# A change to a kernel

A Trainium2 kernel in raw Bass for eight cores. Each change is traced through the code before it is run; then its result is given, and at the end why.

## The inputs

The reference program's inputs, by name, type and shape, before any split over the cores:

~~~text
x: float32 [4, 512, 512]
ctx_1024: float32 [4, 512, 256]
L0_xattn_in_proj_w: float32 [512, 256]
L0_xattn_conv_w: float32 [512, 4]
L0_xattn_conv_b: float32 [512]
L0_xattn_x_proj_w: float32 [48, 512]
L0_xattn_dt_proj_w: float32 [512, 16]
L0_xattn_dt_proj_b: float32 [512]
L0_xattn_A_log: float32 [512, 16]
L0_xattn_D: float32 [512]
L0_ffn_lut: float32 [16]
L0_ffn_gate_idx: int32 [1376, 512]
L0_ffn_up_idx: int32 [1376, 512]
L0_ffn_down_idx: int32 [512, 1376]
~~~

## The kernel

This version passes the check below. Parts that the changes do not touch are left out, as marked.

~~~python
from contextlib import ExitStack
import concourse.bass as bass
import concourse.mybir as mybir
ALU = mybir.AluOpType
ACT = mybir.ActivationFunctionType
AX = mybir.AxisListType
F32 = mybir.dt.float32
F16 = mybir.dt.float16
I32 = mybir.dt.int32
I16 = mybir.dt.int16
P = 128
EPS = 1e-5
INTER = 1376
CORES = 8
def mamba_ffn(nc, ctx_t, x_gate, x_own, win_t, conv_w, conv_b, xproj_t, dt_t, dt_b, a_log, d_skip, lut_rep, shape_c,
              idx_gu, idx_dn, out):
    DM, L = ctx_t.shape
    DI = win_t.shape[1]
    DS = a_log.shape[1]
    DR = dt_t.shape[0]
    KC = conv_w.shape[1]
    NX = xproj_t.shape[1]
    TO, HID = x_own.shape
    ET, KM, TT, ST = DI // P, DM // P, TO // P, HID // P
    OWN = L - TO
    NLUT = 16
    NPAIR = NLUT // 2
    HALF = P // 2
    KG = HID // HALF
    JT = -(-INTER // P)
    NH = 2 * JT
    JD = 5
    NS = NH + JD
    TREE = JT - JD
    GRP = 2
    NGRP = DS // GRP
    DEC_RING = 3
    FAR, EVEN = 2, 6
    HSLOTS = 4
    YSLOTS = 3
    RING = 4
    ACT_LINES = (5, 3, 1, 6, 2, 4, 0)
    LINES = len(ACT_LINES)
    PLANES = NLUT // 2
    def rows(j):
        return min(P, INTER - j * P)
    def width(s):
        return KG * rows(s // 2) if s < NH else 2 * HID
    def gu_col(s):
        return sum(width(t) for t in range(s))
    def units(s):
        return [(c, min(512, width(s) - c)) for c in range(0, width(s), 512)]
    def unit_no(s):
        return sum(len(units(t)) for t in range(s))
    b_d = nc.dram_tensor("b_scratch", [DS, L], F32, kind="Internal").ap()
    ctx = ExitStack()
    with ctx:
        def sem(name):
            return ctx.enter_context(nc.semaphore(name))
        def sb(name, shape, dt=F32, stack=ctx):
            return stack.enter_context(nc.sbuf_tensor(name, shape, dt))
        bank = [ctx.enter_context(nc.psum_tensor(f"bank{i}", [P, 512], F32)) for i in range(8)]
# ... lines 63 to 66 left out
        x1 = sb("x1", [P, TT, HID])
        gz = sb("gz", [P, TT, DI])
        acc_d = sb("acc_d", [P, TT, DI])
        z_t = sb("z_t", [P, TT, DI])
        ct = sb("ct", [P, TT, DS])
# ... lines 72 to 77 left out
        ident, stripe = consts[:, 0:P], consts[:, P:2 * P]
# ... lines 79 to 81 left out
        lut_half, lut_all = lut_s[:, 0:NLUT // 2], lut_s[:, NLUT // 2:]
        lut_d = sb("lut_d", [P, NPAIR])
# ... lines 84 to 87 left out
        sc = sb("sc", [P, 8])
        out_scale, tanh_scale = sc[:, 0:1], sc[:, 1:2]
        half = sb("half", [P, ST])
        neg_ident = sb("neg_ident", [P, P], F16)
        stats = sb("stats", [P, ST, 6])
        mv = sb("mv", [P, ST, 2])
        zsc = sb("zsc", [P, 4, ST])
        stats2 = sb("stats2", [P, TT, 6])
        mv2 = sb("mv2", [P, TT, 2])
        nsc = sb("nsc", [P, 4, TT])
        zn = x1[:].rearrange("p a (b t) -> p (a b) t", t=TO)
        z_tanh = z_t[:].rearrange("p a (b t) -> p (a b) t", t=TO)
        with ExitStack() as before:
# ... lines 101 to 121 left out
        wd_hi, wd_lo = wd[:, :, 0, :], wd[:, :, 1, :]
        pair = sb("pair", [P, 2, NPAIR, HID])
        bit0 = sb("bit0", [P, 2, HID], I16)
        bits = sb("bits", [P, 3, HID], I16)
# ... lines 126 to 130 left out
        xn = sb("xn", [P, TT, KG, 2, HALF])
        xt_hi = sb("xt_hi", [P, KG, TO], F16)
        xt_lo = sb("xt_lo", [P, KG, TO], F16)
        g_tanh = sb("g_tanh", [P, RING, TO])
        q_gate = sb("q_gate", [P, RING, TO])
        h_hi = sb("h_hi", [P, JT, TO], F16)
        sb("under_planes", [P, PLANES * KG * P - TT * HID * 2 - KG * TO - 2 * RING * TO - JT * TO // 2])
        out_sb = sb("out_sb", [P, TT, HID])
        h_lo = sb("h_lo", [P, JT, TO], F16)
        names = """warm_ready cw_loaded cb_loaded vec_loaded consts_loaded lut_loaded xg_loaded proj_loaded
# ... lines 141 to 143 left out
            lnt_ready delta_ready du_ready ctt_ready ct_ready ud_ready ud_copied zstat zpow zn_ready ztanh_ready
            gz_ready gzt_ready gz_copied b_stored idx_cast planes_ready unit_ready unit_copied db_done dec_done scan_done
            ht_ready yp_ready y_even y_odd merged accd_done x1_ready fin_stat npow xn_ready xnt_ready xhi_ready
            xsub_ready xlo_ready negi_ready
            bit0_ready masks_ready pairs_act line_seven picked level wdhi_ready wdlo_ready gu_ready tanh_ready q_ready
            hs_ready hhi_ready hlo_ready dn_ready out_ready out_stored""".split()
        S = {name: sem(name) for name in names}
        idx_loaded = [sem(f"idx_loaded{i}") for i in range(2)]
        in_loaded = [sem(f"in_loaded{k}") for k in range(KM)]
# ... lines 153 to 155 left out
        DEC_BANK = (0, 1, 2)
        CONV_BANK = (7, 3, 4, 5)
        CONV_PE = 2
        XP_ORDER = (2, 0, 3, 1)
        U_ORDER = (2, 3, 0, 1)
        V_COUNT = {2: 1, 3: 2, 0: 4, 1: 6}
        WARM = 9
        GU_BANK = (7, 0, 1, 2)
        OUT_BANK = (3, 4)
        TURN_BANK = (3, 4)
        DECAY_BANK = (5, 6, 7)
        IN_SCAN = 2
        SCAN_STEPS = [min(NS, IN_SCAN + (n * (NS - IN_SCAN)) // (DS - 1)) for n in range(DS + 1)]
        assert SCAN_STEPS[DS] == NS
        GATES = ((), (0,), (1, 2), (3, 4), (5, 6), (7, 8), (9,), (10,))
        assert TREE == 6 and [j for g in GATES for j in g] == list(range(JT))
        def idx_count(s):
            return sum(16 if t < NH else 32 for t in range(s % 2, s + 1, 2))
        def decay_bank(n, et):
            return bank[DECAY_BANK[(n * ET + et) % DEC_RING]]
        @block.sync
        def _(sp):
            def load_idx(s):
                if s >= 2:
                    sp.wait_ge(S["idx_cast"], s - 1)
                if s < NH:
                    w = width(s)
                    sp.dma_start(idx_in[:, s % 2, 0:w], idx_gu[:, gu_col(s):gu_col(s) + w])\
                        .then_inc(idx_loaded[s % 2], 16)
                else:
                    j = s - NH
                    for side in range(2):
                        sp.dma_start(idx_in[side * HALF:(side + 1) * HALF, s % 2, :].rearrange("p (a h) -> p a h", a=2),
                                     idx_dn[:, j * HID:(j + 1) * HID].rearrange("(a p) h -> p a h", a=2))\
                            .then_inc(idx_loaded[s % 2], 16)
            for k in range(KM):
                sp.dma_start(ctx_sb[:, k, :], ctx_t[k * P:(k + 1) * P, :]).then_inc(in_loaded[k], 16)
                sp.dma_start(win_sb[:, k, :], win_t[k * P:(k + 1) * P, :]).then_inc(in_loaded[k], 16)
            sp.dma_start(xproj_sb[:], xproj_t.rearrange("(t p) k -> p t k", p=P)).then_inc(S["proj_loaded"], 16)
            sp.dma_start(dt_sb[:], dt_t).then_inc(S["proj_loaded"], 16)
            sp.wait_ge(in_loaded[KM - 1], 32)
            sp.dma_start(xg_sb[:], x_gate.rearrange("(s p) h -> p s h", p=P)).then_inc(S["xg_loaded"], 16)
            load_idx(0)
            load_idx(1)
            load_idx(2)
            sp.wait_ge(S["xdbl_copied"], 1)
            sp.dma_start(b_d, xdbl[DR:DR + DS, :]).then_inc(S["b_stored"], 16)
            sp.wait_ge(S["b_stored"], 16)
            sp.wait_ge(S["xp_ready"], ET)
            for g in range(NGRP):
                if g >= 2:
                    for s in range(SCAN_STEPS[(g - 2) * GRP], SCAN_STEPS[(g - 1) * GRP]):
                        if s + 2 < NS:
                            load_idx(s + 2)
                    sp.wait_ge(S["db_done"], (g - 1) * GRP)
                sp.dma_start(b_rows[:, g % 2], b_d[g * GRP:(g + 1) * GRP, :].partition_broadcast(P))\
                    .then_inc(b_loaded[g % 2], 16)
                if g == 1:
                    load_idx(3)
            for s in range(SCAN_STEPS[DS - 2 * GRP], NS - 2):
                load_idx(s + 2)
            sp.wait_ge(S["idx_cast"], NS)
            sp.dma_start(out_sb[:], x_own.rearrange("(c p) h -> p c h", p=P)).then_inc(S["x_loaded"], 16)
            for tt in range(TT):
                sp.wait_ge(S["out_ready"], tt + 1)
                sp.dma_start(out[tt * P:(tt + 1) * P, :], out_sb[:, tt, :]).then_inc(S["out_stored"], 16)
            sp.wait_ge(S["out_stored"], TT * 16)
        @block.gpsimd
        def _(pool):
            pool.memset(half[:], -0.5).then_inc(S["half_ready"], 1)
            for et in range(ET):
                pool.memset(xpad[:, et, 0:KC - 1], 0.0).then_inc(S["pad_zero"], 1)
# ... lines 228 to 232 left out
            pool.tensor_scalar(xproj_sb[:], xproj_sb[:], 0.5, 1.0, ALU.mult, ALU.mult).then_inc(S["proj_half"], 1)
            pool.wait_ge(S["vec_loaded"], 48)
            pool.tensor_scalar(d_half, vec[:, 2, :], 0.5, 1.0, ALU.mult, ALU.mult).then_inc(S["halves_ready"], 1)
            pool.tensor_scalar(neg_ident[:], ident, -1.0, 1.0, ALU.mult, ALU.mult).then_inc(S["negi_ready"], 1)
            pool.wait_ge(S["zstat"], ST + 3)
            pool.wait_ge(S["half_ready"], 1)
            pool.tensor_tensor(zsc[:, 2, :], zsc[:, 0, :], half[:], ALU.pow).then_inc(S["zpow"], 1)
            pool.wait_ge(S["zpow"], 1)
            pool.tensor_scalar(zsc[:, 3, :], zsc[:, 2, :], 0.5, 1.0, ALU.mult, ALU.mult).then_inc(S["zpow"], 1)
            pool.wait_ge(S["zpow"], 2)
            for st in range(ST):
                pool.tensor_scalar(zn[:, st, :], xg_sb[:, st, 0:TO], zsc[:, 1, st:st + 1], zsc[:, 3, st:st + 1],
                                   ALU.add, ALU.mult).then_inc(S["zn_ready"], 1)
            pool.dma_start(idx_d[:], idx_dn[:, JD * HID:].rearrange("p (j h) -> p j h", j=TREE)).then_inc(S["idxd_loaded"], 16)
            def state(n):
# ... lines 248 to 259 left out
            def add(n):
                pool.wait_ge(S["yp_ready"], (n + 1) * TT)
                if n == 0:
                    pool.wait_ge(S["ud_copied"], TT)
                if n % 2 == 0:
                    if n >= 2:
                        pool.wait_ge(S["y_even"], 16 * (n // 2))
                    pool.dma_start(acc_d[:], y_part[:, n % YSLOTS], accum_op=ALU.add).then_inc(S["y_even"], 16)
                else:
                    if n >= 5:
                        pool.wait_ge(S["y_odd"], 16 * ((n - 3) // 2))
                    pool.dma_start(z_t[:], y_part[:, n % YSLOTS], accum_op=ALU.add).then_inc(S["y_odd"], 16)
            def merge():
                pool.wait_ge(S["yp_ready"], (DS - 1) * TT)
                pool.wait_ge(S["planes_ready"], PLANES * NS)
                pool.wait_ge(S["y_odd"], 16 * (DS // 2 - 2))
                pool.tensor_tensor(z_t[:], z_t[:], y_part[:, (DS - 2) % YSLOTS], ALU.add).then_inc(S["merged"], 1)
                pool.wait_ge(S["merged"], 1)
                pool.wait_ge(S["y_even"], 16 * (DS // 2 - 1))
                pool.tensor_tensor(acc_d[:], acc_d[:], z_t[:], ALU.add).then_inc(S["merged"], 1)
            for n in range(1, DS):
                if n == DS - 1:
                    add(n - 2)
                state(n)
                if 2 <= n < DS - 1 and n != 3:
                    add(n - 2)
            merge()
            pool.wait_ge(S["fin_stat"], 4)
            pool.tensor_tensor(nsc[:, 2, :], nsc[:, 0, :], half[:, 0:TT], ALU.pow).then_inc(S["npow"], 1)
            pool.wait_ge(S["npow"], 1)
            pool.tensor_scalar(nsc[:, 3, :], nsc[:, 2, :], 256.0, 1.0, ALU.mult, ALU.mult).then_inc(S["npow"], 1)
        @block.scalar
        def _(act):
            act.dma_start(cw[:], conv_w.rearrange("(t p) k -> p t k", p=P)).then_inc(S["cw_loaded"], 16)
# ... lines 294 to 302 left out
            def copy_units(s):
                for i, (c, w) in enumerate(units(s)):
                    k = unit_no(s) + i
                    act.wait_ge(S["unit_ready"], k + 1)
                    if s < NH:
                        act.copy(w_gu[:, gu_col(s) + c:gu_col(s) + c + w], bank[DEC_BANK[k % 3]][:, 0:w])\
                            .then_inc(S["unit_copied"], 1)
                    else:
                        r = slice(i * HALF, (i + 1) * HALF)
                        act.copy(wd_hi[r, s - NH, :], bank[DEC_BANK[k % 3]][0:HALF, :])
                        act.copy(wd_lo[r, s - NH, :], bank[DEC_BANK[k % 3]][HALF:P, :]).then_inc(S["unit_copied"], 1)
            def cast(s):
                act.wait_ge(idx_loaded[s % 2], idx_count(s))
                if s >= 2:
                    act.wait_ge(S["planes_ready"], (s - 1) * PLANES)
                w = width(s)
                act.activation(idx_s[:, s % 2, 0:w], idx_in[:, s % 2, 0:w], ACT.Identity, bias=below)\
                    .then_inc(S["idx_cast"], 1)
            def decay(r):
                n, et = r // ET, r % ET
                if r >= DEC_RING:
                    act.wait_ge(S["scan_done"], r - DEC_RING + 1)
                if n == 0:
                    act.wait_ge(S["delta_ready"], et + 1)
                act.activation(decay_bank(n, et)[:], delta[:, et, :], ACT.Exp,
                               scale=neg_a[:, et, n:n + 1]).then_inc(S["dec_done"], 1)
# ... lines 329 to 397 left out
            for n in range(DS):
# ... lines 399 to 403 left out
                if n == 1:
                    for tt in range(TT):
                        act.wait_ge(S["gzt_ready"], tt + 1)
                        act.copy(gz[:, tt, :], bank[TURN_BANK[tt]][:]).then_inc(S["gz_copied"], 1)
                if n:
                    for s in range(SCAN_STEPS[n - 1], SCAN_STEPS[n]):
                        copy_units(s)
                        if s + 2 < NS:
                            cast(s + 2)
                if n + 1 < DS:
                    for r in range((n + 1) * ET, (n + 1) * ET + DEC_RING):
                        decay(r)
                    weigh(n)
            def lines(j):
                act.wait_ge(S["bit0_ready"], j + 1)
                if j < 2:
                    act.wait_ge(S["ht_ready"], (DS - 2 + 2 * j) * TT)
                for k in ACT_LINES:
                    if j >= 2 and k == 6:
                        act.wait_ge(S["picked"], 2 * (j - 1))
                    if j >= 2 and k == 4:
                        act.wait_ge(S["level"], j - 1)
                    if j >= 2 and k == 0:
                        act.wait_ge(S["wdlo_ready"], j - 1)
                    act.activation(pair[:, j % 2, k, :], bit0[:, j % 2, :], ACT.Identity, scale=lut_d[:, k:k + 1],
                                   bias=lut_all[:, 2 * k:2 * k + 1]).then_inc(S["pairs_act"], 1)
            def high_down(j):
                act.wait_ge(S["level"], j + 1)
                if j == 0:
                    act.wait_ge(S["scan_done"], DS * ET)
                    act.wait_ge(S["merged"], 2)
                act.copy(wd_hi[:, JD + j, :], pair[:, j % 2, 0, :]).then_inc(S["wdhi_ready"], 1)
            def gate(j):
                r = rows(j)
                act.wait_ge(S["gu_ready"], j + 1)
                if j >= RING:
                    act.wait_ge(S["q_ready"], j - RING + 1)
                act.activation(g_tanh[0:r, j % RING, :], bank[GU_BANK[j % 4]][0:r, 0:TO], ACT.Tanh,
                               scale=tanh_scale[0:r, :]).then_inc(S["tanh_ready"], 1)
            def high_h(j):
                r = rows(j)
                act.wait_ge(S["hs_ready"], j + 1)
                act.copy(h_hi[0:r, j, :], q_gate[0:r, j % RING, :]).then_inc(S["hhi_ready"], 1)
            lines(0)
            lines(1)
            for g in range(KG // 2):
                act.wait_ge(S["xnt_ready"], g + 1)
                act.copy(xt_hi[:, 2 * g:2 * g + 2, :], bank[3 + g][:].rearrange("p (a t) -> p a t", t=TO))\
                    .then_inc(S["xhi_ready"], 1)
            for g in range(KG // 2):
                act.wait_ge(S["xsub_ready"], g + 1)
                act.copy(xt_lo[:, 2 * g:2 * g + 2, :], bank[3 + g][:].rearrange("p (a t) -> p a t", t=TO))\
                    .then_inc(S["xlo_ready"], 1)
            for j in range(TREE):
                for i in GATES[j]:
                    gate(i)
                high_down(j)
                if j:
                    for i in GATES[j - 1]:
                        high_h(i)
                if j + 2 < TREE:
                    lines(j + 2)
            for j in range(TREE, TREE + 2):
                for i in GATES[j]:
                    gate(i)
                for i in GATES[j - 1]:
                    high_h(i)
            high_h(JT - 1)
        @block.vector
        def _(dve):
            dve.memset(warm[:], 0.0).then_inc(S["warm_ready"], 1)
# ... lines 475 to 516 left out
            def take(i):
                et = U_ORDER[i]
                dve.wait_ge(S["vh_ready"], V_COUNT[et])
                dve.scalar_tensor_tensor(u_sb[:, et, :], v_tanh[:, et, :], 1.0, delta[:, et, :],
                                         ALU.add, ALU.mult).then_inc(S["u_ready"], 1)
# ... lines 522 to 587 left out
            def scans(n):
                dve.wait_ge(S["db_done"], n + 1)
                for et in range(ET):
                    dve.wait_ge(S["dec_done"], n * ET + et + 1)
                    dve.tensor_tensor_scan(h[:, n % HSLOTS, et, :], decay_bank(n, et)[:],
                                           h[:, n % HSLOTS, et, :], 0.0, ALU.mult, ALU.add).then_inc(S["scan_done"], 1)
            def last_output(n):
                dve.wait_ge(S["merged"], 2)
                dve.wait_ge(S["ct_ready"], 1)
                for tt in range(TT):
                    dve.wait_ge(S["ht_ready"], n * TT + tt + 1)
                    dve.scalar_tensor_tensor(acc_d[:, tt, :], bank[TURN_BANK[tt]][:], ct[:, tt, n:n + 1],
                                             acc_d[:, tt, :], ALU.mult, ALU.add).then_inc(S["accd_done"], 1)
            for n in range(DS):
                scans(n)
                if n == 0:
                    dve.wait_ge(S["ztanh_ready"], 1)
                    dve.scalar_tensor_tensor(zn, z_tanh, 1.0, zn, ALU.add, ALU.mult).then_inc(S["gz_ready"], 1)
                for s in range(SCAN_STEPS[n], SCAN_STEPS[n + 1]):
                    planes(s)
            def lowest_bit(j):
                if j == 0:
                    dve.wait_ge(S["idxd_loaded"], 16)
                    dve.wait_ge(S["db_done"], DS)
                if j >= 2:
                    dve.wait_ge(S["pairs_act"], (j - 1) * LINES)
                dve.tensor_scalar(bit0[:, j % 2, :], idx_d[:, j, :], 1, None, ALU.bitwise_and)\
                    .then_inc(S["bit0_ready"], 1)
            def line_seven(j):
                dve.wait_ge(S["bit0_ready"], j + 1)
                if j < 2:
                    dve.wait_ge(S["ht_ready"], (DS - 2 + 2 * j) * TT)
                else:
                    dve.wait_ge(S["picked"], 2 * (j - 2) + 1)
                dve.tensor_scalar(pair[:, j % 2, NPAIR - 1, :], bit0[:, j % 2, :], lut_d[:, NPAIR - 1:NPAIR],
                                  lut_all[:, NLUT - 2:NLUT - 1], ALU.mult, ALU.add).then_inc(S["line_seven"], 1)
            def low_down(j):
                dve.wait_ge(S["wdhi_ready"], j + 1)
                dve.tensor_tensor(wd_lo[:, JD + j, :], pair[:, j % 2, 0, :], wd_hi[:, JD + j, :], ALU.subtract)\
                    .then_inc(S["wdlo_ready"], 1)
            def mask(j, i):
                if j >= 1:
                    if i < 2:
                        dve.wait_ge(S["picked"], 2 * (j - 1) + i + 1)
                    else:
                        dve.wait_ge(S["level"], j)
                dve.tensor_scalar(bits[:, i, :], idx_d[:, j, :], 2 << i, None, ALU.bitwise_and)\
                    .then_inc(S["masks_ready"], 1)
            def select(j):
                dve.wait_ge(S["pairs_act"], (j + 1) * LINES)
                dve.wait_ge(S["line_seven"], j + 1)
                for i, inc in ((0, S["picked"]), (1, S["picked"]), (2, S["level"])):
                    k = NPAIR >> (i + 1)
                    dst = pair[:, j % 2].rearrange("p (k two r) w -> p k two r w", two=2, r=1 << i)
                    dve.wait_ge(S["masks_ready"], 3 * j + i + 1)
                    if i:
                        dve.wait_ge(S["picked"], 2 * j + i)
                    dve.copy_predicated(dst[:, :, 0, 0, :], bits[:, i:i + 1, :].to_broadcast([P, k, HID]),
                                        dst[:, :, 1, 0, :]).then_inc(inc, 1)
                    if i == 0 and j + 2 < TREE:
                        lowest_bit(j + 2)
                        line_seven(j + 2)
                    if i and j + 1 < TREE:
                        mask(j + 1, i - 1)
            def gate(j):
                r = rows(j)
                dve.wait_ge(S["tanh_ready"], j + 1)
                if j >= RING:
                    dve.wait_ge(S["hlo_ready"], j - RING + 1)
                dve.scalar_tensor_tensor(q_gate[0:r, j % RING, :], g_tanh[0:r, j % RING, :], 1.0,
                                         bank[GU_BANK[j % 4]][0:r, 0:TO], ALU.add, ALU.mult).then_inc(S["q_ready"], 1)
                dve.wait_ge(S["q_ready"], j + 1)
                dve.scalar_tensor_tensor(q_gate[0:r, j % RING, :], bank[GU_BANK[j % 4]][0:r, TO:2 * TO], 2.0 ** -42,
                                         q_gate[0:r, j % RING, :], ALU.mult, ALU.mult).then_inc(S["hs_ready"], 1)
            def low_h(j):
                r = rows(j)
                dve.wait_ge(S["hhi_ready"], j + 1)
                dve.tensor_tensor(h_lo[0:r, j, :], q_gate[0:r, j % RING, :], h_hi[0:r, j, :], ALU.subtract)\
                    .then_inc(S["hlo_ready"], 1)
            lowest_bit(0)
            line_seven(0)
            last_output(DS - 1)
            lowest_bit(1)
            line_seven(1)
            dve.wait_ge(S["accd_done"], TT)
            dve.wait_ge(S["gzt_ready"], TT)
            dve.wait_ge(S["gz_copied"], TT)
            for tt in range(TT):
                dve.tensor_tensor(x1[:, tt], acc_d[:, tt], gz[:, tt], ALU.mult).then_inc(S["x1_ready"], 1)
            dve.wait_ge(S["x_loaded"], 16)
            for tt in range(TT):
                dve.wait_ge(S["x1_ready"], TT + tt)
                dve.tensor_tensor(x1[:, tt], x1[:, tt], out_sb[:, tt], ALU.add).then_inc(S["x1_ready"], 1)
                if tt == 0:
                    for i in range(3):
                        mask(0, i)
                dve.wait_ge(S["x1_ready"], TT + tt + 1)
                m = dve.bn_stats(stats2[:, tt, :], x1[:, tt, :])
            m.then_inc(S["fin_stat"], 1)
            dve.wait_ge(S["fin_stat"], 1)
            for tt in range(TT):
                m = dve.bn_aggr(mv2[:, tt, :], stats2[:, tt, :])
            m.then_inc(S["fin_stat"], 1)
            dve.wait_ge(S["fin_stat"], 2)
            dve.tensor_scalar(nsc[:, 0, :], mv2[:, :, 1], EPS, None, ALU.add).then_inc(S["fin_stat"], 1)
            dve.tensor_scalar(nsc[:, 1, :], mv2[:, :, 0], -1.0, None, ALU.mult).then_inc(S["fin_stat"], 1)
            dve.wait_ge(S["npow"], 2)
            dve.wait_ge(S["unit_ready"], unit_no(NS))
            for tt in range(TT):
                dve.tensor_scalar(xn[:, tt], x1[:, tt].rearrange("p (g w) -> p g w", w=HALF).unsqueeze(2)
                                  .broadcast_to([P, KG, 2, HALF]), nsc[:, 1, tt:tt + 1], nsc[:, 3, tt:tt + 1],
                                  ALU.add, ALU.mult).then_inc(S["xn_ready"], 1)
            select(0)
            mask(1, 2)
            low_down(0)
            for j in range(1, TREE):
                select(j)
                for i in GATES[j]:
                    gate(i)
                if j + 1 < TREE:
                    mask(j + 1, 2)
                low_down(j)
                for i in GATES[j - 1]:
                    low_h(i)
            for j in range(TREE, TREE + 2):
                for i in GATES[j]:
                    gate(i)
                for i in GATES[j - 1]:
                    low_h(i)
            low_h(JT - 1)
            for tt in range(TT):
                dve.wait_ge(S["dn_ready"], tt + 1)
                dve.scalar_tensor_tensor(out_sb[:, tt, :], bank[OUT_BANK[tt]][:], out_scale, x1[:, tt, :],
                                         ALU.mult, ALU.add).then_inc(S["out_ready"], 1)
        @block.tensor
        def _(pe):
# ... lines 724 to 782 left out
            def turn_gate(tt):
                pe.wait_ge(S["gz_ready"], 1)
                pe.wait_ge(S["yp_ready"], tt + 1)
                for st in range(ST):
                    m = pe.transpose(bank[TURN_BANK[tt]][:, st * P:(st + 1) * P], zn[:, st, tt * P:(tt + 1) * P], ident)
                m.then_inc(S["gzt_ready"], 1)
# ... lines 789 to 802 left out
            for n in range(DS):
# ... lines 804 to 806 left out
                if n == 0:
                    for tt in range(TT):
                        turn_gate(tt)
            pe.wait_ge(S["accd_done"], TT)
            pe.wait_ge(S["xn_ready"], TT)
            for g in range(KG // 2):
                for i in range(2 * TT):
                    a, tt = i // TT, i % TT
                    m = pe.matmul(bank[3 + g][:, i * P:(i + 1) * P],
                                  xn[:, tt, 2 * g + a].rearrange("p two w -> p (two w)"), ident, is_transpose=True,
                                  start=(i == 0), stop=(i == 2 * TT - 1))
                m.then_inc(S["xnt_ready"], 1)
            pe.wait_ge(S["negi_ready"], 1)
            for g in range(KG // 2):
                pe.wait_ge(S["xhi_ready"], g + 1)
                pe.matmul(bank[3 + g][:], neg_ident[:], xt_hi[:, 2 * g:2 * g + 2, :].rearrange("p a t -> p (a t)"),
                          start=False, stop=True, skip_group_check=True).then_inc(S["xsub_ready"], 1)
            def gate_up(j):
                r = rows(j)
                if j == 0:
                    pe.wait_ge(S["unit_copied"], unit_no(NS))
                if j >= 4:
                    pe.wait_ge(S["hs_ready"], j - 3)
                for part in range(2):
                    c0 = gu_col(2 * j + part)
                    for g in range(KG):
                        if j == 0 and part == 0:
                            pe.wait_ge(S["xlo_ready"], g // 2 + 1)
                        for i, v in enumerate((xt_hi, xt_lo)):
                            m = pe.matmul(bank[GU_BANK[j % 4]][0:r, part * TO:(part + 1) * TO],
                                          w_gu[:, c0 + g * r:c0 + (g + 1) * r], v[:, g, :],
                                          start=(g == 0 and i == 0), stop=(g == KG - 1 and i == 1))
                m.then_inc(S["gu_ready"], 1)
            def down(j):
                r = rows(j)
                pe.wait_ge(S["hlo_ready"], j + 1)
                if j >= JD:
                    pe.wait_ge(S["wdlo_ready"], j - JD + 1)
                if j == 0:
                    pe.wait_ge(S["xlo_ready"], KG // 2)
                for tt in range(TT):
                    toks = slice(tt * P, (tt + 1) * P)
                    for i, (v, w) in enumerate(((h_hi, wd_hi), (h_lo, wd_hi), (h_hi, wd_lo))):
                        m = pe.matmul(bank[OUT_BANK[tt]][:], v[0:r, j, toks], w[0:r, j, :],
                                      start=(j == 0 and i == 0), stop=(j == JT - 1 and i == 2))
                    if j == JT - 1:
                        m.then_inc(S["dn_ready"], 1)
            for j in range(JT):
                gate_up(j)
                if j >= 4:
                    down(j - 4)
            for j in range(JT - 4, JT):
                down(j)
def build(nc, shapes):
    args = [nc.dram_tensor(f"in_{k}", shape, dt, kind="ExternalInput").ap() for k, shape, dt in shapes]
    out = nc.dram_tensor("out_0", [256, 512], F32, kind="ExternalOutput").ap()
    mamba_ffn(nc, *args, out)
def kernel(x, ctx_1024, L0_xattn_in_proj_w, L0_xattn_conv_w, L0_xattn_conv_b, L0_xattn_x_proj_w,
# ... lines 865 to 869 left out
    part, half = 128, 64
    def lay(a):
        return np.ascontiguousarray(np.asarray(a))
# ... lines 873 to 875 left out
    gate, up, down = lay(L0_ffn_gate_idx), lay(L0_ffn_up_idx), lay(L0_ffn_down_idx)
# ... lines 877 to 890 left out
    lut_rep = lay(np.concatenate([np.concatenate([np.tile(lut[:nl], (half, 1)), np.tile(lut[nl:], (half, 1))], axis=0),
                                  np.tile(lut, (part, 1))], axis=1))
# ... lines 893 to 910 left out
        cols = np.concatenate([np.arange(h * own, (h + 1) * own), np.arange((1 - h) * own, (2 - h) * own)])
# ... lines 912 to 925 left out
~~~

## The check

Each version is built for the chip and then run in the instruction-level simulator with its race detector on. The run must end, and the outputs must be finite and agree with the reference within bounds. A version can fail by a data race, a semaphore race, a deadlock, NaN or inf, wrong values, a read of memory that it has not written, or a refusal by the build. The simulator fills memory that was never written with NaN and refuses most reads of bytes that still belong to an earlier tile.

## Change 1, to the kernel above

~~~diff
--- before.py
+++ after.py
@@ -88,13 +88,12 @@
         sc = sb("sc", [P, 8])
         out_scale, tanh_scale = sc[:, 0:1], sc[:, 1:2]
         half = sb("half", [P, ST])
-        neg_ident = sb("neg_ident", [P, P], F16)
         stats = sb("stats", [P, ST, 6])
         mv = sb("mv", [P, ST, 2])
         zsc = sb("zsc", [P, 4, ST])
         stats2 = sb("stats2", [P, TT, 6])
         mv2 = sb("mv2", [P, TT, 2])
-        nsc = sb("nsc", [P, 4, TT])
+        nsc = sb("nsc", [P, 3, TT])
         zn = x1[:].rearrange("p a (b t) -> p (a b) t", t=TO)
         z_tanh = z_t[:].rearrange("p a (b t) -> p (a b) t", t=TO)
         with ExitStack() as before:
@@ -144,9 +143,9 @@
             lnt_ready delta_ready du_ready ctt_ready ct_ready ud_ready ud_copied zstat zpow zn_ready ztanh_ready
             gz_ready gzt_ready gz_copied b_stored idx_cast planes_ready unit_ready unit_copied db_done dec_done scan_done
             ht_ready yp_ready y_even y_odd merged accd_done x1_ready fin_stat npow xn_ready xnt_ready xhi_ready
-            xsub_ready xlo_ready negi_ready
+            xlo_ready
             bit0_ready masks_ready pairs_act line_seven picked level wdhi_ready wdlo_ready gu_ready tanh_ready q_ready
-            hs_ready hhi_ready hlo_ready dn_ready out_ready out_stored""".split()
+            hs_ready hhi_ready hlo_ready last_low dn_ready out_ready out_stored""".split()
         S = {name: sem(name) for name in names}
         idx_loaded = [sem(f"idx_loaded{i}") for i in range(2)]
         in_loaded = [sem(f"in_loaded{k}") for k in range(KM)]
@@ -167,8 +166,10 @@
         IN_SCAN = 2
         SCAN_STEPS = [min(NS, IN_SCAN + (n * (NS - IN_SCAN)) // (DS - 1)) for n in range(DS + 1)]
         assert SCAN_STEPS[DS] == NS
-        GATES = ((), (0,), (1, 2), (3, 4), (5, 6), (7, 8), (9,), (10,))
-        assert TREE == 6 and [j for g in GATES for j in g] == list(range(JT))
+        GATES = ((0,), (1, 2), (3, 4), (5,), (6, 7), (8, 9), (10,))
+        assert len(GATES) == TREE + 1 and [j for g in GATES for j in g] == list(range(JT))
+        def early(n):
+            return max(0, SCAN_STEPS[n + 1] - SCAN_STEPS[n] - 1)
         def idx_count(s):
             return sum(16 if t < NH else 32 for t in range(s % 2, s + 1, 2))
         def decay_bank(n, et):
@@ -216,10 +217,13 @@
                 load_idx(s + 2)
             sp.wait_ge(S["idx_cast"], NS)
             sp.dma_start(out_sb[:], x_own.rearrange("(c p) h -> p c h", p=P)).then_inc(S["x_loaded"], 16)
-            for tt in range(TT):
-                sp.wait_ge(S["out_ready"], tt + 1)
-                sp.dma_start(out[tt * P:(tt + 1) * P, :], out_sb[:, tt, :]).then_inc(S["out_stored"], 16)
-            sp.wait_ge(S["out_stored"], TT * 16)
+            sp.wait_ge(S["out_ready"], 2)
+            sp.dma_start(out[0:P, :], out_sb[:, 0, :]).then_inc(S["out_stored"], 16)
+            for c in range(2):
+                cols = slice(c * (HID // 2), (c + 1) * (HID // 2))
+                sp.wait_ge(S["out_ready"], 3 + c)
+                sp.dma_start(out[P:TO, cols], out_sb[:, 1, cols]).then_inc(S["out_stored"], 16)
+            sp.wait_ge(S["out_stored"], 3 * 16)
         @block.gpsimd
         def _(pool):
             pool.memset(half[:], -0.5).then_inc(S["half_ready"], 1)
@@ -233,7 +237,6 @@
             pool.tensor_scalar(xproj_sb[:], xproj_sb[:], 0.5, 1.0, ALU.mult, ALU.mult).then_inc(S["proj_half"], 1)
             pool.wait_ge(S["vec_loaded"], 48)
             pool.tensor_scalar(d_half, vec[:, 2, :], 0.5, 1.0, ALU.mult, ALU.mult).then_inc(S["halves_ready"], 1)
-            pool.tensor_scalar(neg_ident[:], ident, -1.0, 1.0, ALU.mult, ALU.mult).then_inc(S["negi_ready"], 1)
             pool.wait_ge(S["zstat"], ST + 3)
             pool.wait_ge(S["half_ready"], 1)
             pool.tensor_tensor(zsc[:, 2, :], zsc[:, 0, :], half[:], ALU.pow).then_inc(S["zpow"], 1)
@@ -284,10 +287,23 @@
                 if 2 <= n < DS - 1 and n != 3:
                     add(n - 2)
             merge()
-            pool.wait_ge(S["fin_stat"], 4)
-            pool.tensor_tensor(nsc[:, 2, :], nsc[:, 0, :], half[:, 0:TT], ALU.pow).then_inc(S["npow"], 1)
-            pool.wait_ge(S["npow"], 1)
-            pool.tensor_scalar(nsc[:, 3, :], nsc[:, 2, :], 256.0, 1.0, ALU.mult, ALU.mult).then_inc(S["npow"], 1)
+            for tt in range(TT):
+                pool.wait_ge(S["fin_stat"], 6 * tt + 6)
+                pool.tensor_tensor(nsc[:, 2, tt:tt + 1], nsc[:, 0, tt:tt + 1], half[:, tt:tt + 1], ALU.pow)\
+                    .then_inc(S["npow"], 1)
+            def low_down(j):
+                pool.wait_ge(S["wdhi_ready"], j + 1)
+                pool.tensor_tensor(wd_lo[:, JD + j, :], pair[:, j % 2, 0, :], wd_hi[:, JD + j, :], ALU.subtract)\
+                    .then_inc(S["wdlo_ready"], 1)
+            def low_h(j):
+                r = rows(j)
+                pool.wait_ge(S["hhi_ready"], j + 1)
+                pool.tensor_tensor(h_lo[0:r, j, :], q_gate[0:r, j % RING, :], h_hi[0:r, j, :], ALU.subtract)\
+                    .then_inc(S["hlo_ready"], 1)
+            for j in range(TREE):
+                low_down(j)
+                for i in GATES[j]:
+                    low_h(i)
         @block.scalar
         def _(act):
             act.dma_start(cw[:], conv_w.rearrange("(t p) k -> p t k", p=P)).then_inc(S["cw_loaded"], 16)
@@ -406,7 +422,7 @@
                         act.wait_ge(S["gzt_ready"], tt + 1)
                         act.copy(gz[:, tt, :], bank[TURN_BANK[tt]][:]).then_inc(S["gz_copied"], 1)
                 if n:
-                    for s in range(SCAN_STEPS[n - 1], SCAN_STEPS[n]):
+                    for s in range(SCAN_STEPS[n - 1] + early(n - 1), SCAN_STEPS[n]):
                         copy_units(s)
                         if s + 2 < NS:
                             cast(s + 2)
@@ -414,19 +430,19 @@
                     for r in range((n + 1) * ET, (n + 1) * ET + DEC_RING):
                         decay(r)
                     weigh(n)
-            def lines(j):
-                act.wait_ge(S["bit0_ready"], j + 1)
-                if j < 2:
-                    act.wait_ge(S["ht_ready"], (DS - 2 + 2 * j) * TT)
-                for k in ACT_LINES:
-                    if j >= 2 and k == 6:
-                        act.wait_ge(S["picked"], 2 * (j - 1))
-                    if j >= 2 and k == 4:
-                        act.wait_ge(S["level"], j - 1)
-                    if j >= 2 and k == 0:
-                        act.wait_ge(S["wdlo_ready"], j - 1)
-                    act.activation(pair[:, j % 2, k, :], bit0[:, j % 2, :], ACT.Identity, scale=lut_d[:, k:k + 1],
-                                   bias=lut_all[:, 2 * k:2 * k + 1]).then_inc(S["pairs_act"], 1)
+                    for s in range(SCAN_STEPS[n], SCAN_STEPS[n] + early(n)):
+                        copy_units(s)
+                        if s + 2 < NS:
+                            cast(s + 2)
+            def line(j, k):
+                if j >= 2 and k == 6:
+                    act.wait_ge(S["picked"], 2 * (j - 1))
+                if j >= 2 and k == 4:
+                    act.wait_ge(S["level"], j - 1)
+                if j >= 2 and k == 0:
+                    act.wait_ge(S["wdlo_ready"], j - 1)
+                act.activation(pair[:, j % 2, k, :], bit0[:, j % 2, :], ACT.Identity, scale=lut_d[:, k:k + 1],
+                               bias=lut_all[:, 2 * k:2 * k + 1]).then_inc(S["pairs_act"], 1)
             def high_down(j):
                 act.wait_ge(S["level"], j + 1)
                 if j == 0:
@@ -444,31 +460,36 @@
                 r = rows(j)
                 act.wait_ge(S["hs_ready"], j + 1)
                 act.copy(h_hi[0:r, j, :], q_gate[0:r, j % RING, :]).then_inc(S["hhi_ready"], 1)
-            lines(0)
-            lines(1)
+            act.wait_ge(S["bit0_ready"], 1)
+            act.wait_ge(S["ht_ready"], (DS - 2) * TT)
+            for k in ACT_LINES:
+                line(0, k)
+            act.wait_ge(S["bit0_ready"], 2)
+            act.wait_ge(S["ht_ready"], DS * TT)
+            for k in ACT_LINES[:3]:
+                line(1, k)
             for g in range(KG // 2):
                 act.wait_ge(S["xnt_ready"], g + 1)
                 act.copy(xt_hi[:, 2 * g:2 * g + 2, :], bank[3 + g][:].rearrange("p (a t) -> p a t", t=TO))\
                     .then_inc(S["xhi_ready"], 1)
-            for g in range(KG // 2):
-                act.wait_ge(S["xsub_ready"], g + 1)
-                act.copy(xt_lo[:, 2 * g:2 * g + 2, :], bank[3 + g][:].rearrange("p (a t) -> p a t", t=TO))\
-                    .then_inc(S["xlo_ready"], 1)
+            for k in ACT_LINES[3:]:
+                line(1, k)
             for j in range(TREE):
                 for i in GATES[j]:
                     gate(i)
                 high_down(j)
-                if j:
-                    for i in GATES[j - 1]:
-                        high_h(i)
                 if j + 2 < TREE:
-                    lines(j + 2)
-            for j in range(TREE, TREE + 2):
+                    act.wait_ge(S["bit0_ready"], j + 3)
+                    for k in ACT_LINES[:2]:
+                        line(j + 2, k)
                 for i in GATES[j]:
-                    gate(i)
-                for i in GATES[j - 1]:
                     high_h(i)
-            high_h(JT - 1)
+                if j + 2 < TREE:
+                    for k in ACT_LINES[2:]:
+                        line(j + 2, k)
+            for i in GATES[TREE]:
+                gate(i)
+                high_h(i)
         @block.vector
         def _(dve):
             dve.memset(warm[:], 0.0).then_inc(S["warm_ready"], 1)
@@ -591,13 +612,6 @@
                     dve.wait_ge(S["dec_done"], n * ET + et + 1)
                     dve.tensor_tensor_scan(h[:, n % HSLOTS, et, :], decay_bank(n, et)[:],
                                            h[:, n % HSLOTS, et, :], 0.0, ALU.mult, ALU.add).then_inc(S["scan_done"], 1)
-            def last_output(n):
-                dve.wait_ge(S["merged"], 2)
-                dve.wait_ge(S["ct_ready"], 1)
-                for tt in range(TT):
-                    dve.wait_ge(S["ht_ready"], n * TT + tt + 1)
-                    dve.scalar_tensor_tensor(acc_d[:, tt, :], bank[TURN_BANK[tt]][:], ct[:, tt, n:n + 1],
-                                             acc_d[:, tt, :], ALU.mult, ALU.add).then_inc(S["accd_done"], 1)
             for n in range(DS):
                 scans(n)
                 if n == 0:
@@ -621,10 +635,6 @@
                     dve.wait_ge(S["picked"], 2 * (j - 2) + 1)
                 dve.tensor_scalar(pair[:, j % 2, NPAIR - 1, :], bit0[:, j % 2, :], lut_d[:, NPAIR - 1:NPAIR],
                                   lut_all[:, NLUT - 2:NLUT - 1], ALU.mult, ALU.add).then_inc(S["line_seven"], 1)
-            def low_down(j):
-                dve.wait_ge(S["wdhi_ready"], j + 1)
-                dve.tensor_tensor(wd_lo[:, JD + j, :], pair[:, j % 2, 0, :], wd_hi[:, JD + j, :], ALU.subtract)\
-                    .then_inc(S["wdlo_ready"], 1)
             def mask(j, i):
                 if j >= 1:
                     if i < 2:
@@ -633,22 +643,24 @@
                         dve.wait_ge(S["level"], j)
                 dve.tensor_scalar(bits[:, i, :], idx_d[:, j, :], 2 << i, None, ALU.bitwise_and)\
                     .then_inc(S["masks_ready"], 1)
-            def select(j):
-                dve.wait_ge(S["pairs_act"], (j + 1) * LINES)
-                dve.wait_ge(S["line_seven"], j + 1)
-                for i, inc in ((0, S["picked"]), (1, S["picked"]), (2, S["level"])):
-                    k = NPAIR >> (i + 1)
-                    dst = pair[:, j % 2].rearrange("p (k two r) w -> p k two r w", two=2, r=1 << i)
-                    dve.wait_ge(S["masks_ready"], 3 * j + i + 1)
-                    if i:
-                        dve.wait_ge(S["picked"], 2 * j + i)
-                    dve.copy_predicated(dst[:, :, 0, 0, :], bits[:, i:i + 1, :].to_broadcast([P, k, HID]),
-                                        dst[:, :, 1, 0, :]).then_inc(inc, 1)
-                    if i == 0 and j + 2 < TREE:
-                        lowest_bit(j + 2)
-                        line_seven(j + 2)
-                    if i and j + 1 < TREE:
-                        mask(j + 1, i - 1)
+            def select(j, i):
+                k = NPAIR >> (i + 1)
+                dst = pair[:, j % 2].rearrange("p (k two r) w -> p k two r w", two=2, r=1 << i)
+                if i == 0:
+                    dve.wait_ge(S["pairs_act"], (j + 1) * LINES)
+                    dve.wait_ge(S["line_seven"], j + 1)
+                else:
+                    dve.wait_ge(S["picked"], 2 * j + i)
+                dve.wait_ge(S["masks_ready"], 3 * j + i + 1)
+                dve.copy_predicated(dst[:, :, 0, 0, :], bits[:, i:i + 1, :].to_broadcast([P, k, HID]),
+                                    dst[:, :, 1, 0, :]).then_inc(S["level"] if i == 2 else S["picked"], 1)
+                if i == 0 and j + 2 < TREE:
+                    lowest_bit(j + 2)
+                    line_seven(j + 2)
+                if i and j + 1 < TREE:
+                    mask(j + 1, i - 1)
+                if i == 2 and j + 1 < TREE:
+                    mask(j + 1, 2)
             def gate(j):
                 r = rows(j)
                 dve.wait_ge(S["tanh_ready"], j + 1)
@@ -659,65 +671,62 @@
                 dve.wait_ge(S["q_ready"], j + 1)
                 dve.scalar_tensor_tensor(q_gate[0:r, j % RING, :], bank[GU_BANK[j % 4]][0:r, TO:2 * TO], 2.0 ** -42,
                                          q_gate[0:r, j % RING, :], ALU.mult, ALU.mult).then_inc(S["hs_ready"], 1)
-            def low_h(j):
+            def last_low_h(j):
                 r = rows(j)
                 dve.wait_ge(S["hhi_ready"], j + 1)
                 dve.tensor_tensor(h_lo[0:r, j, :], q_gate[0:r, j % RING, :], h_hi[0:r, j, :], ALU.subtract)\
-                    .then_inc(S["hlo_ready"], 1)
+                    .then_inc(S["last_low"], 1)
             lowest_bit(0)
             line_seven(0)
-            last_output(DS - 1)
             lowest_bit(1)
-            line_seven(1)
-            dve.wait_ge(S["accd_done"], TT)
-            dve.wait_ge(S["gzt_ready"], TT)
+            for i in range(3):
+                mask(0, i)
+            dve.wait_ge(S["merged"], 2)
+            dve.wait_ge(S["ct_ready"], 1)
             dve.wait_ge(S["gz_copied"], TT)
-            for tt in range(TT):
-                dve.tensor_tensor(x1[:, tt], acc_d[:, tt], gz[:, tt], ALU.mult).then_inc(S["x1_ready"], 1)
             dve.wait_ge(S["x_loaded"], 16)
             for tt in range(TT):
-                dve.wait_ge(S["x1_ready"], TT + tt)
-                dve.tensor_tensor(x1[:, tt], x1[:, tt], out_sb[:, tt], ALU.add).then_inc(S["x1_ready"], 1)
-                if tt == 0:
-                    for i in range(3):
-                        mask(0, i)
-                dve.wait_ge(S["x1_ready"], TT + tt + 1)
-                m = dve.bn_stats(stats2[:, tt, :], x1[:, tt, :])
-            m.then_inc(S["fin_stat"], 1)
-            dve.wait_ge(S["fin_stat"], 1)
-            for tt in range(TT):
-                m = dve.bn_aggr(mv2[:, tt, :], stats2[:, tt, :])
-            m.then_inc(S["fin_stat"], 1)
-            dve.wait_ge(S["fin_stat"], 2)
-            dve.tensor_scalar(nsc[:, 0, :], mv2[:, :, 1], EPS, None, ALU.add).then_inc(S["fin_stat"], 1)
-            dve.tensor_scalar(nsc[:, 1, :], mv2[:, :, 0], -1.0, None, ALU.mult).then_inc(S["fin_stat"], 1)
-            dve.wait_ge(S["npow"], 2)
+                step = 6 * tt
+                dve.wait_ge(S["ht_ready"], (DS - 1) * TT + tt + 1)
+                dve.scalar_tensor_tensor(acc_d[:, tt, :], bank[TURN_BANK[tt]][:], ct[:, tt, DS - 1:DS],
+                                         acc_d[:, tt, :], ALU.mult, ALU.add).then_inc(S["accd_done"], 1)
+                dve.wait_ge(S["accd_done"], tt + 1)
+                dve.tensor_tensor(x1[:, tt], acc_d[:, tt], gz[:, tt], ALU.mult).then_inc(S["fin_stat"], 1)
+                dve.wait_ge(S["fin_stat"], step + 1)
+                dve.tensor_tensor(x1[:, tt], x1[:, tt], out_sb[:, tt], ALU.add).then_inc(S["fin_stat"], 1)
+                dve.wait_ge(S["fin_stat"], step + 2)
+                dve.bn_stats(stats2[:, tt, :], x1[:, tt, :]).then_inc(S["fin_stat"], 1)
+                dve.wait_ge(S["fin_stat"], step + 3)
+                dve.bn_aggr(mv2[:, tt, :], stats2[:, tt, :]).then_inc(S["fin_stat"], 1)
+                dve.wait_ge(S["fin_stat"], step + 4)
+                dve.tensor_scalar(nsc[:, 0, tt:tt + 1], mv2[:, tt, 1:2], EPS, 2.0 ** -16, ALU.add, ALU.mult)\
+                    .then_inc(S["fin_stat"], 1)
+                dve.tensor_scalar(nsc[:, 1, tt:tt + 1], mv2[:, tt, 0:1], -1.0, None, ALU.mult)\
+                    .then_inc(S["fin_stat"], 1)
             dve.wait_ge(S["unit_ready"], unit_no(NS))
             for tt in range(TT):
+                dve.wait_ge(S["npow"], tt + 1)
                 dve.tensor_scalar(xn[:, tt], x1[:, tt].rearrange("p (g w) -> p g w", w=HALF).unsqueeze(2)
-                                  .broadcast_to([P, KG, 2, HALF]), nsc[:, 1, tt:tt + 1], nsc[:, 3, tt:tt + 1],
+                                  .broadcast_to([P, KG, 2, HALF]), nsc[:, 1, tt:tt + 1], nsc[:, 2, tt:tt + 1],
                                   ALU.add, ALU.mult).then_inc(S["xn_ready"], 1)
-            select(0)
-            mask(1, 2)
-            low_down(0)
-            for j in range(1, TREE):
-                select(j)
+            select(0, 0)
+            for g in range(KG // 2):
+                dve.wait_ge(S["xhi_ready"], g + 1)
+                dve.tensor_tensor(xt_lo[:, 2 * g:2 * g + 2, :], bank[3 + g][:].rearrange("p (a t) -> p a t", t=TO),
+                                  xt_hi[:, 2 * g:2 * g + 2, :], ALU.subtract).then_inc(S["xlo_ready"], 1)
+            line_seven(1)
+            for j in range(TREE):
+                for i in range(1 if j == 0 else 0, 3):
+                    select(j, i)
                 for i in GATES[j]:
                     gate(i)
-                if j + 1 < TREE:
-                    mask(j + 1, 2)
-                low_down(j)
-                for i in GATES[j - 1]:
-                    low_h(i)
-            for j in range(TREE, TREE + 2):
-                for i in GATES[j]:
-                    gate(i)
-                for i in GATES[j - 1]:
-                    low_h(i)
-            low_h(JT - 1)
-            for tt in range(TT):
+            for i in GATES[TREE]:
+                gate(i)
+                last_low_h(i)
+            for c in range(2 * TT):
+                tt, cols = c // 2, slice((c % 2) * (HID // 2), (c % 2 + 1) * (HID // 2))
                 dve.wait_ge(S["dn_ready"], tt + 1)
-                dve.scalar_tensor_tensor(out_sb[:, tt, :], bank[OUT_BANK[tt]][:], out_scale, x1[:, tt, :],
+                dve.scalar_tensor_tensor(out_sb[:, tt, cols], bank[OUT_BANK[tt]][:, cols], out_scale, x1[:, tt, cols],
                                          ALU.mult, ALU.add).then_inc(S["out_ready"], 1)
         @block.tensor
         def _(pe):
@@ -808,19 +817,15 @@
                     for tt in range(TT):
                         turn_gate(tt)
             pe.wait_ge(S["accd_done"], TT)
-            pe.wait_ge(S["xn_ready"], TT)
-            for g in range(KG // 2):
-                for i in range(2 * TT):
-                    a, tt = i // TT, i % TT
-                    m = pe.matmul(bank[3 + g][:, i * P:(i + 1) * P],
-                                  xn[:, tt, 2 * g + a].rearrange("p two w -> p (two w)"), ident, is_transpose=True,
-                                  start=(i == 0), stop=(i == 2 * TT - 1))
-                m.then_inc(S["xnt_ready"], 1)
-            pe.wait_ge(S["negi_ready"], 1)
-            for g in range(KG // 2):
-                pe.wait_ge(S["xhi_ready"], g + 1)
-                pe.matmul(bank[3 + g][:], neg_ident[:], xt_hi[:, 2 * g:2 * g + 2, :].rearrange("p a t -> p (a t)"),
-                          start=False, stop=True, skip_group_check=True).then_inc(S["xsub_ready"], 1)
+            for tt in range(TT):
+                pe.wait_ge(S["xn_ready"], tt + 1)
+                for g in range(KG // 2):
+                    for a in range(2):
+                        m = pe.matmul(bank[3 + g][:, (a * TT + tt) * P:(a * TT + tt + 1) * P],
+                                      xn[:, tt, 2 * g + a].rearrange("p two w -> p (two w)"), ident, is_transpose=True,
+                                      start=(tt == 0 and a == 0), stop=(tt == TT - 1 and a == 1))
+                    if tt == TT - 1:
+                        m.then_inc(S["xnt_ready"], 1)
             def gate_up(j):
                 r = rows(j)
                 if j == 0:
@@ -837,26 +842,34 @@
                                           w_gu[:, c0 + g * r:c0 + (g + 1) * r], v[:, g, :],
                                           start=(g == 0 and i == 0), stop=(g == KG - 1 and i == 1))
                 m.then_inc(S["gu_ready"], 1)
-            def down(j):
+            def down(j, tt):
                 r = rows(j)
-                pe.wait_ge(S["hlo_ready"], j + 1)
+                toks = slice(tt * P, (tt + 1) * P)
+                for i, (v, w) in enumerate(((h_hi, wd_hi), (h_lo, wd_hi), (h_hi, wd_lo))):
+                    m = pe.matmul(bank[OUT_BANK[tt]][:], v[0:r, j, toks], w[0:r, j, :],
+                                  start=(j == 0 and i == 0), stop=(j == JT - 1 and i == 2))
+                if j == JT - 1:
+                    m.then_inc(S["dn_ready"], 1)
+            def down_waits(j):
+                if j == JT - 1:
+                    pe.wait_ge(S["last_low"], 1)
+                else:
+                    pe.wait_ge(S["hlo_ready"], j + 1)
                 if j >= JD:
                     pe.wait_ge(S["wdlo_ready"], j - JD + 1)
                 if j == 0:
                     pe.wait_ge(S["xlo_ready"], KG // 2)
-                for tt in range(TT):
-                    toks = slice(tt * P, (tt + 1) * P)
-                    for i, (v, w) in enumerate(((h_hi, wd_hi), (h_lo, wd_hi), (h_hi, wd_lo))):
-                        m = pe.matmul(bank[OUT_BANK[tt]][:], v[0:r, j, toks], w[0:r, j, :],
-                                      start=(j == 0 and i == 0), stop=(j == JT - 1 and i == 2))
-                    if j == JT - 1:
-                        m.then_inc(S["dn_ready"], 1)
             for j in range(JT):
                 gate_up(j)
                 if j >= 4:
-                    down(j - 4)
-            for j in range(JT - 4, JT):
-                down(j)
+                    down_waits(j - 4)
+                    for tt in range(TT):
+                        down(j - 4, tt)
+            for tt in range(TT):
+                for j in range(JT - 4, JT):
+                    if tt == 0:
+                        down_waits(j)
+                    down(j, tt)
 def build(nc, shapes):
     args = [nc.dram_tensor(f"in_{k}", shape, dt, kind="ExternalInput").ap() for k, shape, dt in shapes]
     out = nc.dram_tensor("out_0", [256, 512], F32, kind="ExternalOutput").ap()
~~~

### Trace

1. The diff, in order.
- `neg_ident` goes; `nsc` shrinks to [P,3,TT]. Semaphores `xsub_ready` and `negi_ready` go, `last_low` comes.
- `GATES` becomes seven groups; `early(n)` is new.
- SP: the output leaves in three DMAs gated by `out_ready` 2, 3, 4.
- Pool: the `negi` op goes; pow per tt; `low_down` and `low_h` move here from DVE.
- ACT: some `copy_units`/`cast` run earlier; `lines` splits into `line(j, k)`; the `xt_lo` copies go; `high_h` comes earlier.
- DVE: last output, x1, statistics and xn run per tt; `select(j, i)`; `xt_lo` by subtraction from banks 3 to 6; `line_seven(1)` moves later, `lowest_bit(1)` and `mask(0, i)` earlier; `last_low_h`; output in four halves.
- PE: transposes tt-outer, subtract matmuls gone, `down` split, tail tt-outer.

2. Sizes. `zn` and the LUT code fit HID=512, TO=256, so TT=2, KG=8, JT=11, NH=22, NS=27. The idioms fit DS=16 and ET=4. Space only shrinks. No printed line still names `neg_ident`, `xsub_ready` or `nsc[:, 3`. The assert holds: seven groups, TREE+1=7, gates 0..10 in order.

3. Does `early` skip or repeat a step? SCAN_STEPS is 2,3,5,7,8,10,12,13,15,17,18,20,22,23,25,27,27. early(0)=0, early(1)=1, early(2)=1, early(3)=0, early(14)=1, early(15)=0. ACT n=1 copies s=2, then early s=3; n=2 copies s=4, then early s=5; n=14 ends with s=25; n=15 starts at 25+1 and copies 26. Each s occurs once, ascending.

4. Can the early copy deadlock? For n=1, `copy_units(3)` needs planes(3), which DVE makes after scans(1). Scans(1) needs the fourth decay, whose issue is in lines left out before the copy code. `cast(5)` needs load_idx(5), which waits `idx_cast` 4, cast(3), already issued after copy_units(1). For n=2, cast(7) needs load_idx(7) in SP's g=3, behind `db_done` 2, which does not need ACT's later work. PE's decode position (lines 804 to 806) is left out. If it follows turn(n) in the same trip, the copy after `weigh(n)` is reachable. This stays an unseen point.

5. Does the per-tt statistics chain count right? `step = 6 * tt`. tt=0 increments `fin_stat` 1 (mult), 2 (add), 3 (stats), 4 (aggr), 5 and 6 (`nsc`); tt=1 runs 7 to 12. Each dependent op waits for the exact predecessor. Pool waits 6, then 12, and reads columns 0, then 1. While Pool handles column 0, DVE writes column 1: disjoint bytes. xn waits `npow` tt+1, which covers `nsc[:,2]` and, through Pool's wait, `nsc[:,1]`. Value: ((var+eps)·2^-16)^-0.5 = 256·rstd, as before.

6. The explicit `gzt_ready` wait on DVE is gone. x1 overlays `zn`, which turn_gate reads. `gz_copied` ≥ TT remains, and ACT incremented it only after `gzt_ready`, so the reads precede. `x1` tt=0 is written while ht for tt=1 may still run: that is bank 4 against DVE's bank 3.

7. Early `mask(0, i)` and `lowest_bit(1)`: do `bits` and `bit0` overlay live scan data? They follow `lowest_bit(0)`, which waits `db_done` 16, and DVE's own scans. `pair` is 32 KiB, guarded by `ht_ready` 28 and 32; the TREE part of `wd`, 12 KiB, is guarded by `merged` 2. Those fit h and y_part, leaving the 5 KiB of bits to something retired by `db_done`. The exact layout is left out.

8. Transposes. For bank 3+g the order is (tt0,a0) start, (tt0,a1), (tt1,a0), (tt1,a1) into disjoint 128-column blocks. By the Trainium skill's PSUM page the start clears the bank's bits, and later writes onto clear bits overwrite. `xnt_ready` fires on tt=1's last matmul per bank. `accd_done` TT is still waited, so banks 3 and 4 are free.

9. `xt_lo`: DVE takes one PSUM operand and one SBUF operand and writes fp16 to SBUF, legal. It waits `xhi_ready` g+1, so ACT has left bank 3+g; ACT may be in 4+g. PE's `down(0)` waits `xlo_ready` 4 before writing bank 3. The value equals the old identity subtraction.

10. `line_seven` order. `select(0,0)` issues line_seven(2) before line_seven(1). The semaphore reads 2 after line_seven(2), and select(1,0) waits ≥2, which does not name line_seven(1). Is pair[1,7] written by then? DVE issues line_seven(1), select(0,1), then select(0,2), which waits `picked` ≥2. That increment comes from select(0,1), later in DVE's FIFO than line_seven(1), and the passing kernel's single `fin_stat` increment after two `bn_stats` rests on the same in-order completion. The Trainium skill says of VectorE that its queue is strict FIFO, and that one intervening DVE op also removed the staleness it measured. The pair is ordered. line_seven(2)'s own wait, `picked` ≥1, protects slot 0 line 7.

11. Selection ring. mask(1,0) waits picked 1, mask(1,1) picked 2, mask(1,2) level 1; `masks_ready` reaches 6 in the order of 3j+i+1. lowest_bit(2) waits pairs_act 7. ACT's lines 5 and 3 of j=2 follow high_down(0), which waited level 1, so select(0,·) is finished. Line 0 waits `wdlo_ready` 1 from Pool's low_down(0), which read pair[0,0]. Middle trip j=3: line 0 of j+2=5 waits wdlo_ready 4, Pool's fourth. No cycle, since low_down(3) needs only wdhi_ready 4.

12. Gate ring. DVE gate(4) in j=2 waits hlo 1 (low_h(0) in Pool j=0); gate(5) waits 2; gate(7) in j=4 waits 4 (j=2); gate(9) in j=5 waits 6 (j=3); gate(10) waits 7 (j=4). ACT gate(9) waits q_ready 6. PE gate_up(4) waits hs 1, gate_up(10) waits 7 and follows down(5), which needs hlo 6 and wdlo 1. All come from earlier groups. Pool's operands are SBUF only and start at partition 0.

13. Tail. The main loop runs down(0..6); the tail runs 7..10 per tt. Waits at tt=0: hlo 8, 9, 10, then last_low 1; wdlo 3 to 6. Pool's low_h covers 0..9, ten increments. `dn_ready` 1 is bank 3, so DVE reads it while PE writes bank 4. `out_ready` 2 covers row block 0; 3 and 4 the two halves; `out_stored` 48 matches three DMAs.

14. Weighing. Nothing printed fails. The riskiest new access is select(1,0) reading line 7 of slot 1 on a shifted count, closed by `dve.wait_ge(S["picked"], 2 * j + i)` in select(0,2). Remaining doubt lies in the unseen decode order on PE and the overlay of `bits`. The forecast is a pass.

Verdict before the run: it passes the check (chance of passing: 82 in 100).

### Result

The version passed the check. It also gave the right result on a Trainium2 chip.

## Why change 1 passed

A near version failed with a semaphore race:

~~~text
SemaphoreRace: DVE (I-1679) increments semaphore 181:hlo_ready from 10 to 11 and is not ordered after PE (I-3137)'s wait for it >= 8, which can be met by Pool (I-293) (incremented it to 8) and also by this update: on hardware the wait may pass after either.
~~~

From that version to this one:

~~~diff
--- before.py
+++ after.py
@@ -146,5 +146,5 @@
             xlo_ready
             bit0_ready masks_ready pairs_act line_seven picked level wdhi_ready wdlo_ready gu_ready tanh_ready q_ready
-            hs_ready hhi_ready hlo_ready dn_ready out_ready out_stored""".split()
+            hs_ready hhi_ready hlo_ready last_low dn_ready out_ready out_stored""".split()
         S = {name: sem(name) for name in names}
         idx_loaded = [sem(f"idx_loaded{i}") for i in range(2)]
@@ -676,5 +676,5 @@
                 dve.wait_ge(S["hhi_ready"], j + 1)
                 dve.tensor_tensor(h_lo[0:r, j, :], q_gate[0:r, j % RING, :], h_hi[0:r, j, :], ALU.subtract)\
-                    .then_inc(S["hlo_ready"], 1)
+                    .then_inc(S["last_low"], 1)
             lowest_bit(0)
             line_seven(0)
@@ -852,5 +852,8 @@
                     m.then_inc(S["dn_ready"], 1)
             def down_waits(j):
-                pe.wait_ge(S["hlo_ready"], j + 1)
+                if j == JT - 1:
+                    pe.wait_ge(S["last_low"], 1)
+                else:
+                    pe.wait_ge(S["hlo_ready"], j + 1)
                 if j >= JD:
                     pe.wait_ge(S["wdlo_ready"], j - JD + 1)
~~~

The easiest place to break was the handover of `h_lo` to PE. Pool's `low_h` makes rows 0 to 9, ten increments of `hlo_ready`, and DVE's `last_low_h(10)` makes the last. DVE waits only for `hhi_ready` 11, and its preceding gate(10) waited for `hlo_ready` 7. Nothing makes DVE wait for Pool's low_h(7), (8) or (9).

The near version let DVE increment `hlo_ready` too. Seven Pool increments plus DVE's one then reach the 8 that `down_waits(7)` wants, so PE could read `h_lo[:, 7]` before Pool writes it (not run on a chip). That is the message's pair: DVE's update against PE's wait for >= 8, also met by Pool. gate_up(10) precedes that wait on PE, so DVE's update can come first. The wait for 7 is safe, since DVE's update follows gate(10)'s own wait for 7.

The passing version gives DVE's row its own semaphore: `.then_inc(S["last_low"], 1)` and, for `JT - 1`, `pe.wait_ge(S["last_low"], 1)`. `hlo_ready` then has only Pool as incrementer, and a count of 8 names row 7. The deciding rule comes from the message: a wait must not be reachable by an unordered update from another engine standing in for a missing one that the wait is meant to count.

The trace in hindsight. The forecast was right. Steps 12 and 13 come nearest: they count ten Pool increments, gate(10)'s wait for 7 and one `last_low`, and those counts recompute correctly. But the trace never asked why `last_low` is separate; step 14 ranked the shifted `line_seven` count highest instead. That count does hold: `line_seven(1)` precedes `select(0,1)`, whose increment `select(0,2)` waits for.

Step 4 left PE's decode position and the fourth decay to unprinted lines, and step 7 guessed the overlay of `bits` and `bit0`. The pass settles both for the simulator; the right result on the chip agrees with them but orders nothing.

To carry over. When a change moves most of a loop's work to another engine but leaves the last item behind, list every incrementer of the shared semaphore. For each wait, check whether the remaining engine's update can stand in for a missing one.
